# A change to a kernel

A Trainium2 kernel in raw Bass. Each change is traced through the code before it is run; then its result is given, and at the end why.

## The inputs

The reference program's inputs, by name, type and shape:

~~~text
x: float32 [8, 192, 48, 48]
L0_conv_in_proj_w: float32 [768, 192]
L0_conv_conv_w: float32 [384, 1, 3, 3]
L0_conv_conv_b: float32 [384]
L0_conv_x_proj_w: float32 [4, 44, 384]
L0_conv_dt_w: float32 [4, 384, 12]
L0_conv_dt_b: float32 [4, 384]
L0_conv_A_logs: float32 [1536, 16]
L0_conv_Ds: float32 [1536]
L0_conv_ln_w: float32 [384]
L0_conv_ln_b: float32 [384]
L0_conv_out_proj_w: float32 [192, 384]
L1_conv_w_qkv: float32 [576, 192]
L1_conv_b_qkv: float32 [576]
L1_conv_w_dw: float32 [576, 1, 3, 3]
L1_conv_b_dw: float32 [576]
L1_conv_w_proj: float32 [192, 192]
L1_conv_b_proj: float32 [192]
L1_conv_temperature: float32 [4, 1, 1]
~~~

## The kernel

This version passes the check below. Parts that the changes do not touch are left out, as marked.

~~~python
from contextlib import ExitStack
import numpy as np
import concourse.bass as bass
from concourse import mybir
F32 = mybir.dt.float32
BF16 = mybir.dt.bfloat16
ALU = mybir.AluOpType
ACT = mybir.ActivationFunctionType
ds = bass.ds
NB, C, H, W = 8, 192, 48, 48
L = H * W
CP = 96
CT = C // CP
DI = 384
J = DI // 128
K, N, R = 4, 16, 12
CH = 8 * W
NC = L // CH
# ... lines 19 to 23 left out
MT = L // 128
# ... lines 25 to 28 left out
U = 0
DTS = U + 2 * J * L
# ... lines 31 to 37 left out
DEL, DU, DBU, HB = (XS + i * JC for i in (0, 2, 4, 8))
SCAN_END = HB + NH * JC
STG = Y
HT = SCAN_END
CT_T = HT + JC
POOL_N = (0, 3, 6, 9)
TURN_N = (1, 4, 7, 10, 13)
DVE_N = tuple(i for i in range(N) if i not in POOL_N + TURN_N)
NP, ND, NT = len(POOL_N), len(DVE_N), 3 * len(TURN_N)
SUM_AT = {0: 3, 2: 4, 3: 6, 5: 7, 6: 9, 8: 10, 9: 12, 11: 13, 12: 14, 14: 16, 15: 17}
SUM_ORDER = tuple(sorted(SUM_AT, key=SUM_AT.get))
NS = len(SUM_ORDER)
ADD_AT = {5: 0, 8: 1, 11: 2}
DELTA_AT = {1: 0, 4: 1, 7: 2}
X_AT = {2: 0, 5: 1, 8: 2}
SOFT = ((3, "abs", 0), (4, "exp", 0), (5, "ln", 0), (6, "abs", 1), (7, "exp", 1), (8, "ln", 1),
        (9, "abs", 2), (10, "exp", 2), (11, "ln", 2))
SOFT_N = {(op, j): n + 1 for n, (i, op, j) in enumerate(SOFT)}
LN_AT = {i: j for i, op, j in SOFT if op == "ln"}
GM = 6
Z = 0
SQ = J * L
PADS = PAD + 4
V = 0
XP2 = V + PAIRS * L
XN1 = XP2 + 3 * PADS
AREA = SCAN_END + 2 * JC
X = AREA - CT * L
VT = X - MT * PAIRS * 128
KZ = VT - PAIRS * L
Q = KZ - PAIRS * L
PB = Q - 4 * QC
XPAD = J * L
XF = XPAD + PADS + 8
KS = XN1 + CT * L
SUMS = KS + 10 * MT
WQ = SUMS + 128
WPR = WQ + CT * QT * 128
XPAD2 = WPR + PAIRS * C + 4
# ... lines 77 to 82 stand in the diff
def build(nc, t, out):
    ctx = ExitStack()
    with ctx:
        def sb(name, shape, dt=F32):
            return ctx.enter_context(nc.sbuf_tensor(name, shape, dt))
        def sem(name):
            return ctx.enter_context(nc.semaphore(name))
        w_in = sb("w_in", [CP, CT, 2 * DI])
        w_xp = sb("w_xp", [128, J, 2, 128])
        w_dt = sb("w_dt", [128, K, DI])
        ident = sb("ident", [128, 128])
        a_neg = sb("a_neg", [128, J, K, N])
        d_skip = sb("d_skip", [128, J, K])
        d_sum = sb("d_sum", [128, J, 2])
        d_diag = sb("d_diag", [128, J, 128])
        w_cv = sb("w_cv", [128, J, 9])
        b_cv = sb("b_cv", [128, J])
        b_dt = sb("b_dt", [128, J, K])
        ln_w = sb("ln_w", [128, J])
        ln_b = sb("ln_b", [128, J])
        w_out = sb("w_out", [128, J, C])
        gmat = sb("gmat", [CP, CP])
        mean_m = sb("mean_m", [128, 128])
        b_qkv = sb("b_qkv", [128, QT])
        w_dw = sb("w_dw", [128, QT, 9])
        b_dw = sb("b_dw", [128, QT])
        b_pr = sb("b_pr", [CP, CT])
        t_q = sb("t_q", [128, PAIRS])
        t_all = sb("t_all", [128, HEADS])
        t_neg = sb("t_neg", [128, HEADS])
        hones = sb("hones", [128, 128])
        hind = sb("hind", [128, 2])
        ssel = sb("ssel", [128, 2])
        eps5 = sb("eps5", [128, 1])
        ntiny = sb("ntiny", [128, 1])
        stiny = sb("stiny", [128, 1])
        ones = sb("ones", [128, 1])
        ln_shift = sb("ln_shift", [128, 1])
        zeros = sb("zeros", [128, J])
# ... lines 122 to 139 left out
        ps = ctx.enter_context(nc.psum_tensor("ps", [128, 8, 512], F32))
        def ar(off, n, p0=0, p1=128):
            return area[p0:p1, off:off + n]
        u_v = ar(U, 2 * J * L).rearrange("p (o j l) -> p o j l", o=2, j=J)
        dts = ar(DTS, L)
        row_b = ar(ROWB, 2 * ROWS * CH).rearrange("p (s r l) -> p s r l", s=2, r=ROWS)
        row_c = ar(ROWC, 2 * ROWS * CH).rearrange("p (s r l) -> p s r l", s=2, r=ROWS)
        stage = ar(STG, 2 * L, 0, 4 * N).rearrange("p (o l) -> p o l", o=2)
# ... lines 148 to 153 left out
        c_t = ar(CT_T, 2 * MT * 32).rearrange("p (t n) -> p t n", n=32)
# ... lines 155 to 167 left out
        vt = ar(VT, PAIRS * MT * 128).rearrange("p (i m c) -> p i m c", i=PAIRS, m=MT)
        xp2 = [ar(XP2 + i * PADS, PAD).rearrange("p (h w) -> p h w", h=HP) for i in range(3)]
        kr = ar(KS, 2 * MT)
        kn = ar(KS + 2 * MT, PAIRS * 2 * MT).rearrange("p (i m) -> p i m", i=PAIRS)
        ksc = ar(KS + 6 * MT, PAIRS * 2 * MT).rearrange("p (i m) -> p i m", i=PAIRS)
# ... lines 173 to 202 left out
        xp_mm = sem("xp_mm")
        xp_ev = sem("xp_ev")
        xp_dv = sem("xp_dv")
# ... lines 206 to 209 left out
        da = sem("da")
        scan = sem("scan")
# ... lines 212 to 216 left out
        ct_mm = sem("ct_mm")
        ct_cp = sem("ct_cp")
# ... lines 219 to 225 left out
        dp_v = sem("dp_v")
# ... lines 227 to 260 left out
        loads = [
            (w_in[:], t["w_in"]), (w_xp[:], t["w_xp"]), (w_dt[:], t["w_dt"]),
# ... lines 263 to 265 left out
            (b_qkv[:], t["b_qkv"]), (w_dw[:], t["w_dw"]), (b_dw[:], t["b_dw"]),
            (b_pr[:], t["b_pr"]), (t_q[:], t["t_q"]), (t_all[:], t["t_all"]), (hones[:], t["hones"]),
            (hind[:], t["hind"]), (ssel[:], t["ssel"]),
        ]
        block = ctx.enter_context(nc.Block())
        def alone(e):
            e.sem_inc(passed, 1)
        def barrier(e, b, i):
            alone(e)
            e.drain().then_inc(phase, 1)
            e.wait_ge(phase, b * 8 + 4 * (i + 1))
        def wait_stored(e, b):
            e.wait_ge(stored, b * 16 + 16)
        def wait_conv(e, b, j):
            e.wait_ge(conv, b * 54 + (18 * j + 18))
        def wait_cv2(e, b, i):
            e.wait_ge(cv2, b * 108 + (18 * i + 18))
        def snap(e, v):
            return v if isinstance(v, int) else e.snap(v)
        def conv_taps(e, base, i, done, src, dst, w, bias):
            base = snap(e, base + 18 * i)
            acc = dst.rearrange("p (h w) -> p h w", h=H)
            for tap in range(9):
                dy, dx = divmod(tap, 3)
                for half in range(2):
                    r = H // 2 * half
                    a, x = acc[:, r:r + H // 2], src[:, r + dy:r + dy + H // 2, dx:dx + W]
                    if tap == 0:
                        e.tensor_scalar(a, x, w[:, i, 0:1], bias[:, i:i + 1], ALU.mult, ALU.add).then_inc(done, 1)
                    else:
                        e.wait_ge(done, base + (2 * tap - 1 + half))
                        e.scalar_tensor_tensor(out=a, in0=x, scalar=w[:, i, tap:tap + 1], in1=a,
                                               op0=ALU.mult, op1=ALU.add).then_inc(done, 1)
        def conv_qkv(e, b, i):
            p, kind = divmod(i, 3)
            e.wait_ge(qk_ev, b * 36 + (6 * i + 6 + 2))
            conv_taps(e, b * 108, i, cv2, xp2[i % 3], (v_v[:, p], q_v[:, p], kz[:, p])[kind], w_dw, b_dw)
        def copy_vt(e, b, p, g):
            n = (min(4 * g + 4, MT) - 4 * g) * 128
# ... lines 305 to 310 stand in the diff
            return u_v[:, 1, j].rearrange("p (w h) -> p w h", w=W), u_v[:, 0, j].rearrange("p (h w) -> p w h", h=H)
        def walk(e, body):
            order = [(k, c) for k in range(K) for c in range(NC)]
            for i, (k, c) in enumerate(order):
                body(k, c, c % 2, order[i - 1] if i else None, order[i + 1] if i + 1 < len(order) else None)
        def pos(k, c):
            return c * CH if k < 2 else (NC - 1) * CH - c * CH
        def rev(ap, k):
            return ap if k < 2 else ap[:, ::-1]
        def turn_at(m):
            for t, n in enumerate(TURN_N):
                if n + 1 <= m <= n + 3:
                    return n, 3 * t + m - n - 1, m - n - 1
            return None
        def ct_group(q):
            return q // 3, 8 * (q % 3), (8, 8, 2)[q % 3], (0, 1, 4, 5, 6, 7)[q]
        def y_chunk(k, c):
            if k % 2 == 0:
                return y_v[:, :, ds(pos(k, c), CH)]
            return y_v.rearrange("p j (h w) -> p j w h", h=H)[:, :, ds(c * 8 if k < 2 else (NC - 1) * 8 - c * 8, 8), :]
        def y_psum(k):
            p = ps[:, 5:8, 0:CH]
            return p if k % 2 == 0 else p.rearrange("p j (w h) -> p j w h", w=8)
        @block.sync
        def _(e):
            for dst, src in loads:
                e.dma_start(dst, src).then_inc(consts, 16)
            e.dma_start(xf, t["x"][0:1].rearrange("o (t p) l -> p (o t) l", p=CP)).then_inc(x_in, 16)
            def row_group(g, k, c, q, first, dst, landed):
                alone(e)
                e.dma_start(dst[:, q % 2], rows[k % 2:k % 2 + 1, 2 * N * (k // 2) + first + ROWS * q:
                                               2 * N * (k // 2) + first + ROWS * (q + 1), ds(pos(k, c), CH)]
                            .broadcast_to([128, ROWS, CH])).then_inc(landed[q % 2], 16)
            def b_group(g, k, c, q):
                e.wait_ge(dbus, g * 16 + (ROWS * q + ROWS))
                row_group(g, k, c, q, 0, row_b, b_in)
            def c_group(g, k, c, q):
                before = ROWS * ((q + 2) % 4) + ROWS
                e.wait_ge(hcp, g * NP + (NP * (q // 2) + sum(n < before for n in POOL_N)))
                alone(e)
                e.wait_ge(c_ps, g * ND + (ND * (q // 2) + sum(n < before for n in DVE_N)))
                row_group(g, k, c, q, N, row_c, c_in)
            def store_x(b, k, c):
                dst = xi_d[ds(b + 1, 1), k:k + 1].rearrange("o j p l -> p (o j l)")
                e.wait_ge(unit_ev, b * 2 * UC + c * 2 + (2 * NC * k + 1))
                alone(e)
# ... lines 357 to 359 left out
            def store_z(b, k, c):
                e.wait_ge(unit_ev, b * 2 * UC + c * 2 + (2 * NC * k + 2))
                alone(e)
                e.dma_start(z_d[ds(b + 1, 1), k:k + 1].rearrange("o j p l -> p (o j l)")[:, ds(c * CH, CH)], z_st[:])\
                    .then_inc(z_out, 16)
            def load_x(b, k, c):
                e.wait_ge(unit_mm, b * 2 * UC + c * 2 + (2 * NC * k + 2))
                alone(e)
                e.dma_start(xz[:], xn_d[ds(b + 1, 1)].rearrange("o p t l -> p (o t) l")[:, :, ds(c * CH, CH)])\
                    .then_inc(xz_in, 16)
            def scan_rows(b):
                e.wait_ge(xn_out, b * 16 + 16)
                alone(e)
                e.wait_ge(xp_dv, b * 12 + 3)
                alone(e)
                e.dma_start(rows[0][:, 0:CH], stage[:, 0, 0:CH]).then_inc(rows_out[0], 16)
                e.wait_ge(rows_out[0], b * 32 + 16)
                alone(e)
                b_group(e.snap(b * 24), 0, 0, 0)
                e.wait_ge(xp_dv, b * 12 + 8)
                alone(e)
                e.dma_start(rows[0][:, CH:L], stage[:, 0, CH:L]).then_inc(rows_out[0], 16)
                def body(k, c, par, last, nxt):
                    g = e.snap(b * 24 + (c + k * NC))
                    for q in range(4):
                        if q == 1 and last and last[0] < UK:
                            store_x(b, *last)
                            store_z(b, *last)
                        if q == 1 and k < UK:
                            load_x(b, k, c)
                        if q == 1 and k == UK and last[0] < UK:
                            e.wait_ge(dp_u, b * 24 + UC)
                            alone(e)
                            e.wait_ge(z_out, b * 16 * UC + 16)
                            alone(e)
# ... lines 395 to 397 left out
                        elif nxt:
                            if not last:
                                e.wait_ge(rows_out[0], b * 32 + 32)
                                alone(e)
                            if nxt[0] != k and nxt[0] == 1:
                                e.wait_ge(rows_out[1], b * 16 + 16)
                                alone(e)
                            b_group(g + 1, *nxt, 0)
                        c_group(g, k, c, q)
                        if q == 0 and not last:
                            e.wait_ge(xp_dv, b * 12 + 14)
                            alone(e)
                            e.dma_start(rows[1], stage[:, 1]).then_inc(rows_out[1], 16)
                walk(e, body)
            def image(b, nxt):
# ... lines 413 to 420 left out
                alone(e)
                e.dma_start(xn_d[ds(b + 2, 1)].rearrange("o p t l -> p (o t) l"), xf).then_inc(xn_out, 16)
                e.wait_ge(xi_out, b * 16 * UC + 16 * UC + 16)
                alone(e)
                e.wait_ge(n_mm, b * 14 + 14)
                alone(e)
                e.wait_ge(xi_top, 16)
                for j in range(J):
                    if j == 2:
                        e.wait_ge(conv, b * 54 + (54 + 18))
                        alone(e)
# ... lines 432 to 443 left out
            with e.Fori(0, NB - 2) as b:
                image(b, b + 2)
                alone(e)
            for b in range(NB - 2, NB):
                image(b, NB - 1)
                alone(e)
            e.wait_ge(stored, (NB + 1) * 16)
        @block.tensor
        def _(e):
            e.wait_ge(consts, 16 * len(loads))
            e.wait_ge(prepared, 13)
            def group_sum(n, step):
                e.wait_ge(gn_v, n * GN_OPS + (14 + 4 * step))
                e.matmul(ps[0:CP, 5, 8 * step:8 * step + CT], gmat[:], (gq[:], gmv[:, :, 0])[step == 0],
                         start=True, stop=True).then_inc(gn_p, 1)
            group_sum(0, 0)
            group_sum(0, 1)
            e.wait_ge(gn_v, GN_OPS)
            for j in range(J):
                if j:
                    e.wait_ge(in_ev, 3 * j)
                for q in range(3):
                    for s in range(2):
                        for k in range(CT):
                            m = e.matmul(ps[:, 2 * q + s, 0:CH], w_in[:, k, j * 128:(j + 1) * 128],
                                         xf[:, k, (2 * q + s) * CH:(2 * q + s + 1) * CH], start=k == 0, stop=k == CT - 1)
                    m.then_inc(in_mm, 1)
            e.wait_ge(in_ev, 9)
            for j in range(J):
                for c in range(NC):
                    e.wait_ge(z_ge, 6 * j + c + 1)
                    for k in range(CT):
                        m = e.matmul(ps[:, c, 0:CH], w_in[:, k, DI + j * 128:DI + (j + 1) * 128],
                                     xf[:, k, c * CH:(c + 1) * CH], start=k == 0, stop=k == CT - 1)
                    m.then_inc(z_mm, 1)
            e.wait_ge(z_ge, 24)
            group_sum(1, 0)
            group_sum(1, 1)
            e.wait_ge(gn_v, 2 * GN_OPS)
            def front(b):
                def x_proj(o, c):
                    if c == 0:
                        e.wait_ge(gel if o == 0 else uwh, b * 3 + 3)
# ... lines 487 to 494 stand in the diff
                    e.wait_ge(xp_ev, b * 12 + (6 * o + 8))
                    e.wait_ge(xp_dv, b * 12 + (6 * o + 8))
                    if o == 1:
                        e.wait_ge(dp_v, b * 72 + 3)
                    alone(e)
                    for q in range(3 * o, 3 * o + 3):
                        _, t0, n, bank = ct_group(q)
                        for i in range(n):
                            t = t0 + i
                            m = e.matmul(ps[:, bank, 64 * i:64 * i + 64], stage[:, o, t * 128:(t + 1) * 128],
                                         ident[0:4 * N, 0:4 * N], is_transpose=True)
                        m.then_inc(ct_mm, 1)
                for c in range(NC):
                    x_proj(0, c)
                    if c == 1:
                        e.wait_ge(xp_ev, b * 12 + 3)
                        e.wait_ge(x2s, b * 12 + 4)
                        for j in range(J):
                            e.matmul(ps[:, 5 + j, 0:CH], w_dt[64:128, 0, j * 128:(j + 1) * 128], dts[64:128, 0:CH],
                                     start=True, stop=True).then_inc(dp_mm, 1)
                for c in range(NC):
                    x_proj(1, c)
                    if c == 1:
                        turn_c(0)
                turn_c(1)
            def scan_phase(b):
                def delta_tile(k, c, j, bank=0):
                    e.matmul(ps[:, bank, 0:CH], w_dt[:, k, j * 128:(j + 1) * 128], dts[:, ds(pos(k, c), CH)],
                             start=True, stop=True).then_inc(dp_mm, 1)
                e.wait_ge(ct_cp, b * GM + GM)
                def turn(g, m):
                    n, at, tt = turn_at(m)
                    if tt == 0:
                        e.wait_ge(scan, g * 48 + (3 + 3 * n + 3))
                    e.wait_ge(turn_cp, g * NT + (NT + at))
                    for j in range(J):
                        i = e.matmul(ps[:, 0, j * 128:(j + 1) * 128], hb[:, n % NH, j, tt * 128:(tt + 1) * 128],
                                     ident[:], is_transpose=True)
                    i.then_inc(turn_mm, 1)
                def turned_sum(g, m):
                    n, at, tt = turn_at(m)
                    e.wait_ge(turn_cp, g * NT + (NT + at + 1))
                    for j in range(J):
                        i = e.matmul(ps[:, 5 + j, tt * 128:(tt + 1) * 128], ht[:, tt, j * 128:(j + 1) * 128], ident[:],
                                     start=False, stop=False)
                    i.then_inc(turn_sum, 1)
                def state_sum(g, i):
                    if i in POOL_N:
                        e.wait_ge(hcp, g * NP + (NP + POOL_N.index(i) + 1))
                    else:
                        e.wait_ge(hcs, g * ND + (1 + DVE_N.index(i) + 1))
                    for j in range(J):
                        if i == 0:
                            e.wait_ge(yev, g * 3 + (j + 1))
                        m = e.matmul(ps[:, 5 + j, 0:CH], ident[:], hb[:, i % NH, j], start=i == 0, stop=i == N - 1)
                    m.then_inc(ysum, 1)
                def slot(g, m):
                    for i in SUM_ORDER:
                        if SUM_AT[i] == m and i in POOL_N:
                            state_sum(g, i)
                    if turn_at(m):
                        turn(g, m)
                    if turn_at(m - 1):
                        turned_sum(g, m - 1)
                    for i in SUM_ORDER:
                        if SUM_AT[i] == m and i in DVE_N:
                            state_sum(g, i)
                def unit(k, h, gd, i):
                    e.wait_ge(hcs, gd + (1 + DVE_N.index((8, 12)[i]) + 1))
                    e.wait_ge(xz_in, h * 16 + 16)
                    for t in range(CT):
                        at = i * DI + k * 128
                        m = e.matmul(ps[:, 1, 0:CH], w_in[:, t, at:at + 128], xz[:, t], start=t == 0, stop=t == CT - 1)
                    m.then_inc(unit_mm, 1)
                def body(k, c, par, last, nxt):
                    g = e.snap(b * 24 + (c + k * NC))
                    gd = e.snap(g * ND)
                    h = e.snap(b * UC + (c + k * NC)) if k < UK else None
                    for m in range(N):
                        j = DELTA_AT.get(m) if nxt else None
                        if j is not None:
                            e.wait_ge(hcs, gd + (1, 2, 3)[j])
                            delta_tile(*nxt, j, 1)
                        if k < UK and m in UNIT_AT:
                            unit(k, h, gd, UNIT_AT.index(m))
                        if m < 2 and last:
                            slot(g - 1, N + m)
                        slot(g, m)
                        if m in ADD_AT:
                            j = ADD_AT[m]
                            if k == 0:
                                e.matmul(ps[:, 5 + j, 0:CH], d_diag[:, j], u_v[:, 0, j, ds(pos(k, c), CH)],
                                         start=False, stop=False)
                            else:
                                e.matmul(y_psum(k)[:, j], ident[:], y_chunk(k, c)[:, j], start=False, stop=False)
                walk(e, body)
                g = e.snap(b * 24 + 23)
                slot(g, N)
                slot(g, N + 1)
            def back(b):
                alone(e)
                with e.Fori(0, 3) as cc:
                    for s in range(2):
                        e.wait_ge(cen, b * 6 + cc * 2 + (s + 1))
                        for j in range(J):
                            m = e.matmul(ps[:, 6 + s, 0:CH], mean_m[:], y_v[:, j, ds(cc * 2 * CH + s * CH, CH)],
                                         start=j == 0, stop=j == J - 1)
                        m.then_inc(mu_mm, 1)
                def variance(c):
                    e.wait_ge(sqs, b * 6 + (c + 1))
                    e.wait_ge(nrm, b * 18 + (3 * c + 3))
                    for j in range(J):
                        m = e.matmul(ps[:, c % 2, 0:CH], mean_m[:], sq_v[:, j, c * CH:(c + 1) * CH],
                                     start=j == 0, stop=j == J - 1)
                    m.then_inc(var_mm, 1)
                def out_proj(c):
                    e.wait_ge(gate, b * 18 + (3 * c + 3))
                    for h in range(CT):
                        e.wait_ge(x1s, b * 12 + (2 * c + h + 1))
                        for j in range(J):
                            m = e.matmul(ps[0:CP, 2 + 2 * (c % 2) + h, 0:CH], w_out[:, j, h * CP:(h + 1) * CP],
                                         y_v[:, j, c * CH:(c + 1) * CH], start=j == 0, stop=j == J - 1)
                        m.then_inc(o_mm, 1)
                for c in range(NC):
                    variance(c)
                    if c >= 2:
                        out_proj(c - 2)
                out_proj(NC - 2)
                out_proj(NC - 1)
            def attention(b):
# ... lines 625 to 628 left out
                alone(e)
# ... lines 630 to 637 left out
                def transpose_v(p, g):
                    if g >= 2:
                        e.wait_ge(vt_ev, b * 10 + (5 * p + g - 1))
                    for m in range(4 * g, min(4 * g + 4, MT)):
# ... lines 642 to 651 left out
                def k_norms(p):
                    e.wait_ge(qsq, b * 4 + 2 * p + 2)
                    for m in range(MT):
# ... lines 655 to 662 left out
                for p in range(PAIRS):
# ... lines 664 to 700 left out
                    alone(e)
                    for c in range(3):
# ... lines 703 to 713 left out
                        def values(w):
# ... lines 715 to 718 left out
                            for s in range(2):
                                i = e.matmul(ps[64 * h:64 * h + 64, 6 + s, 0:CH], vt[:, p, m, 64 * h:64 * h + 64],
                                             pb[:, w % 4, s * CH:(s + 1) * CH], start=m == 0, stop=m == MT - 1)
                            i.then_inc(pv, 1)
                        scores(0)
                        for m in range(MT):
                            if m + 1 < MT:
# ... lines 726 to 749 left out
        def _(e):
# ... lines 751 to 767 left out
            for s, v in ((xp_dv, 2), (scan, 3), (hcs, 1), (yev, 3), (cen, 2), (x1s, 4), (x2s, 4), (nrm, 6), (stored, 16), (unit_mm, 2), (xi_out, 16),
# ... lines 769 to 773 left out
                    for i in range(6):
                        e.bn_stats(gst[:, k, i], x[:, k, i * CH:(i + 1) * CH]).then_inc(gn_v, 1)
            def groupnorm(n, q, x, xn):
                g = snap(e, n * GN_OPS)
                e.wait_ge(gn_v, g + 12)
                alone(e)
                for k in range(CT):
                    e.bn_aggr(gmv[:, k], gst[:, k].rearrange("p a c -> p (a c)")).then_inc(gn_v, 1)
                e.wait_ge(gn_v, g + 14)
                e.wait_ge(gn_p, n * 2 + 1)
                e.tensor_tensor(gdm[:], gmv[:, :, 0], ps[0:CP, 5, 0:CT], ALU.subtract).then_inc(gn_v, 1)
                e.tensor_copy(gmean[:], ps[0:CP, 5, 0:CT]).then_inc(gn_v, 1)
                e.wait_ge(gn_v, g + 16)
                e.tensor_tensor(gd2[:], gdm[:], gdm[:], ALU.mult).then_inc(gn_v, 1)
                e.wait_ge(gn_v, g + 17)
                e.tensor_tensor(gq[:], gd2[:], gmv[:, :, 1], ALU.add).then_inc(gn_v, 1)
                e.wait_ge(gn_a, n * 2 + 2)
                e.scalar_tensor_tensor(out=gnb[:, q], in0=gmean[:], scalar=-1.0, in1=grs[:, q],
                                       op0=ALU.mult, op1=ALU.mult).then_inc(gn_v, 1)
                e.wait_ge(gn_v, g + 19)
                for k in range(CT):
                    e.tensor_scalar(xn[:, k], x[:, k], grs[:, q, k:k + 1], gnb[:, q, k:k + 1],
                                    ALU.mult, ALU.add).then_inc(gn_v, 1)
            def conv_tiles(b, first=False):
                for j in range(J):
                    if first:
                        e.wait_ge(pad0, 3)
                        e.wait_ge(in_ev, 3 * j + 3)
                    else:
                        e.wait_ge(xi_in[j % 2], b * (16, 32)[j != 1] + (16 * (j // 2 + 1) - (16, 32)[j != 1]))
                    conv_taps(e, b * 54, j, conv, xpads[j % 2], u_v[:, 0, j], w_cv, b_cv)
            e.wait_ge(x_in, 16)
            channel_stats(xf)
            groupnorm(0, 0, xf, xf)
            conv_tiles(0, True)
            e.wait_ge(x_in, 32)
            channel_stats(xf)
            groupnorm(1, 0, xf, xf)
            def delta(g, par, j, bank=1):
# ... lines 813 to 851 stand in the diff
                    g16, g48, gd = e.snap(g * 16), e.snap(g * 48), e.snap(g * ND)
                    for i in range(N):
                        e.wait_ge(dbus, g16 + (8 + i + 1))
                        e.wait_ge(carry, g16 + (i + 13))
                        free, before = (i - NH) % N, i < NH
                        if free in TURN_N:
                            e.wait_ge(turn_mm, g * NT + ((NT, 0)[before] + 3 * TURN_N.index(free) + 3))
                        else:
                            e.wait_ge(ysum, g * NS + ((NS, 0)[before] + SUM_ORDER.index(free) + 1))
                        for j in range(J):
                            e.wait_ge(da, g48 + (3 * i + j + 1))
# ... lines 863 to 868 stand in the diff
                            times_c(g, i - 1)
                        if nxt and i in LN_AT:
                            delta(g + 1, 1 - par, LN_AT[i])
                def times_c(g, i):
                    if i not in DVE_N:
                        return
                    d = DVE_N.index(i)
                    e.wait_ge(scan, g * 48 + (3 + 3 * i + 3))
                    e.wait_ge(c_ps, g * ND + (ND + d + 1))
                    e.wait_ge(carry, g * 16 + (N + i + 1))
                    e.tensor_tensor(hb[:, i % NH], hb[:, i % NH], ps[:, 1:2, 0:CH].broadcast_to([128, J, CH]),
                                    ALU.mult).then_inc(hcs, 1)
                walk(e, body)
                times_c(e.snap(b * 24 + 23), N - 1)
            def back(b):
                alone(e)
                with e.Fori(0, 3) as cc:
                    for s in range(2):
                        o = y_v[:, :, ds(cc * 2 * CH + s * CH, CH)]
                        e.wait_ge(mu_mm, b * 6 + cc * 2 + (s + 1))
                        e.tensor_tensor(o, o, ps[:, 6 + s:7 + s, 0:CH].broadcast_to([128, J, CH]),
                                        ALU.subtract).then_inc(cen, 1)
                e.wait_ge(cen, b * 6 + 8)
                alone(e)
                def gated(c):
                    e.wait_ge(rsd, b * 12 + (2 * c + 2))
                    for j in range(J):
                        o = y_v[:, j, c * CH:(c + 1) * CH]
                        e.scalar_tensor_tensor(out=o, in0=o, scalar=ln_w[:, j:j + 1], in1=ps[:, c % 2, 0:CH],
                                               op0=ALU.mult, op1=ALU.mult).then_inc(nrm, 1)
                    e.wait_ge(z_ge, b * 3 + (24 + 3))
                    for j in range(J):
                        o = y_v[:, j, c * CH:(c + 1) * CH]
                        e.wait_ge(nrm, b * 18 + (6 + 3 * c + j + 1))
                        e.scalar_tensor_tensor(out=o, in0=o, scalar=ln_b[:, j:j + 1], in1=z_v[:, j, c * CH:(c + 1) * CH],
                                               op0=ALU.add, op1=ALU.mult).then_inc(gate, 1)
                def residual(c):
                    for h in range(CT):
                        xo = x_v[:, h, c * CH:(c + 1) * CH]
# ... lines 908 to 984 left out
        def _(e):
            e.wait_ge(consts, 16 * len(loads))
            e.activation(a_neg[:], a_neg[:], ACT.Exp).then_inc(exp_a, 1)
            for s, v in ((z_ge, 6), (qk_ev, 2), (ex, 3), (o_ev, 1), (xp_ev, 2), (c_ps, ND)):
                e.sem_inc(s, v)
            e.wait_ge(prepared, 13)
            def group_std(n, q):
                e.wait_ge(gn_p, n * 2 + 2)
                e.activation(glog[:], ps[0:CP, 5, 8:8 + CT], ACT.Ln, bias=eps5[0:CP]).then_inc(gn_a, 1)
                e.wait_ge(gn_a, n * 2 + 1)
                e.activation(grs[:, q], glog[:], ACT.Exp, scale=-0.5).then_inc(gn_a, 1)
            def pad_tile(j):
                for q in range(3):
                    e.wait_ge(in_mm, j * 3 + (q + 1))
                    e.activation(xpads[j % 2][:, 16 * q + 1:16 * q + 17, 1:1 + W].rearrange("p (a h) w -> p a h w", a=2),
                                 ps[:, 2 * q:2 * q + 2, 0:CH].rearrange("p a (h w) -> p a h w", w=W),
                                 ACT.Copy).then_inc(in_ev, 1)
            e.preload_act_table_set("natural_log_exp_and_others")
            group_std(0, 0)
            for j in range(J):
                if j == 2:
                    wait_conv(e, 0, 0)
                pad_tile(j)
            for j in range(J):
                for c in range(NC):
                    e.wait_ge(z_mm, 6 * j + c + 1)
                    e.activation(z_first[:, j, c * CH:(c + 1) * CH], ps[:, c, 0:CH], ACT.Copy).then_inc(z_ge, 1)
            group_std(1, 0)
            def softplus(g, par, k, op, j, bank=1, h=None):
                x, y = dlt[:, par, j], du[:, par, j]
                if op == "x":
                    e.wait_ge(dp_mm, g * 3 + (j + 1))
                    e.activation(x, ps[:, bank, 0:CH], ACT.Identity, bias=b_dt[:, j, k:k + 1]).then_inc(dp_rd, 1)
                elif op == "abs":
                    e.wait_ge(dp_rd, g * 3 + (j + 1))
                    e.activation(y, x, ACT.Abs).then_inc(dp_a, 1)
                elif op == "exp":
                    e.wait_ge(dp_a, g * 9 + SOFT_N["abs", j])
                    e.activation(y, y, ACT.Exp, scale=-1.0).then_inc(dp_a, 1)
                else:
                    e.wait_ge(dp_a, g * 9 + SOFT_N["exp", j])
                    if bank == 1 and j < 2:
                        e.wait_ge(dp_rd, g * 3 + (j + 2))
                    if bank == 1 and j == 2:
                        e.wait_ge(hcs, g * ND + (1 + DVE_N.index(8) + 1 - ND))
# ... lines 1030 to 1040 stand in the diff
                    wait_conv(e, b, j)
                    e.activation(u_v[:, 0, j], u_v[:, 0, j], ACT.Gelu).then_inc(gel, 1)
                e.preload_act_table_set("natural_log_exp_and_others")
# ... lines 1044 to 1059 stand in the diff
                    e.activation(hst[:, i], src, ACT.Copy).then_inc(carry, 1)
                def c_copy(g, i, nxt, h=None):
                    if i not in DVE_N:
                        return
                    if nxt and i == 2:
                        e.wait_ge(dp_rd, g * 3 + (3 + 1))
                    if h is not None and i == 14:
                        e.wait_ge(unit_ev, h * 2 + 2)
                    if nxt and i in (5, 8, 11):
                        e.wait_ge(dp_v, g * 3 + (3 + (i - 2) // 3))
                    d = DVE_N.index(i)
                    q = i // ROWS
                    e.wait_ge(c_in[q % 2], g * 32 + (16 * (q // 2) + 16))
                    e.wait_ge(hcs, g * ND + (d + 1))
                    e.activation(ps[:, 1, 0:CH], row_c[:, q % 2, i % ROWS], ACT.Copy).then_inc(c_ps, 1)
                def turned_product(g, k, c, m):
                    n, at, tt = turn_at(m)
                    t = c * 3 if k < 2 else (NC - 1) * 3 - c * 3
                    e.wait_ge(turn_mm, g * NT + (NT + at + 1))
                    e.wait_ge(turn_sum, g * NT + (NT + at - 2))
                    e.activation(ht[:, tt], ps[:, 0, 0:CH], ACT.Copy,
                                 scale=c_t[:, ds(t + (k % 2 * MT + tt), 1), k // 2 * N + n]).then_inc(turn_cp, 1)
                def unit_out(h, i):
                    e.wait_ge(unit_mm, h * 2 + (2 + i + 1))
                    e.wait_ge(xi_out if i == 0 else z_out, h * 16 + 16)
                    if i == 0:
                        e.activation(x_st[:, 1:9, 1:1 + W], ps[:, 1, 0:CH].rearrange("p (h w) -> p h w", w=W),
                                     ACT.Copy).then_inc(unit_ev, 1)
                    else:
                        e.activation(z_st[:], ps[:, 1, 0:CH], ACT.Copy).then_inc(unit_ev, 1)
                def store_y(g, k, c, j):
# ... lines 1091 to 1098 stand in the diff
                    h = e.snap(b * UC + (c + k * NC)) if k < UK else None
                    e.wait_ge(dp_v, g * 3 + 3)
                    for i in range(N):
                        if nxt and i == 3:
                            e.wait_ge(dbus, g16 + 8)
                        for j in range(J):
# ... lines 1105 to 1110 stand in the diff
                                store_y(g - 1, *last, j + 1)
                            if j == 1 and i < 2 and last:
                                turned_product(g - 1, *last, N - 1 + i)
                            elif j == 1 and turn_at(i - 1):
                                turned_product(g, k, c, i - 1)
                        if i == 0 and last:
                            hold_state(*last, N - 1)
                            c_copy(g - 1, N - 1, None)
                        if i >= 1:
                            hold_state(k, c, i - 1)
                        if k < UK and i - 1 in UNIT_AT:
                            unit_out(h, UNIT_AT.index(i - 1))
                        if nxt and i in LN_AT:
                            softplus(g + 1, 1 - par, nxt[0], "ln", LN_AT[i], h=h if i == 11 else None)
                        if i >= 1:
                            c_copy(g, i - 1, nxt, h)
                        if i == 2 and last:
                            if k == 0:
                                e.wait_ge(rows_out[0], b * 32 + 32)
                                e.wait_ge(rows_out[1], b * 16 + 16)
                            store_y(g - 1, *last, 0)
                        if nxt:
                            for at, op, j in SOFT:
                                if at == i and op != "ln":
                                    softplus(g + 1, 1 - par, nxt[0], op, j)
                walk(e, body)
                e.wait_ge(scan, b * 1152 + (1152 + 3))
                hold_state(K - 1, NC - 1, N - 1)
                g = e.snap(b * 24 + 23)
                c_copy(g, N - 1, None)
                turned_product(g, K - 1, NC - 1, N - 1)
                turned_product(g, K - 1, NC - 1, N)
                for j in range(J):
                    store_y(g, K - 1, NC - 1, j)
            def back(b):
                alone(e)
                e.preload_act_table_set("gelu_and_others")
                e.wait_ge(z_in, b * 16 + 16)
                for j in range(J):
# ... lines 1150 to 1162 left out
            def attention(b):
                group_std(b * 2 + 2, 1)
                def pad_qkv(i):
                    if i >= 3:
                        wait_cv2(e, b, i - 3)
                    alone(e)
# ... lines 1169 to 1192 left out
                def k_norms(p):
                    e.wait_ge(n_mm, b * 14 + (7 * p + 7))
                    root(ps[:, 2, 0:2 * MT], kn[:, p], ksc[:, p], ksc[:, p], k_ac, b * 6 + 3 * p)
                for p in range(PAIRS):
# ... lines 1197 to 1224 left out
                    alone(e)
                    for c in range(3):
                        turn = e.snap(b * 6 + (c + 3 * p))
                        base = e.snap(turn * 36)
                        for w in range(2 * MT):
# ... lines 1230 to 1235 left out
                        e.wait_ge(pv, base + (2 * MT + 4))
                        e.activation(q_v[:, p, ds(c * QC, QC)].rearrange("p (s l) -> p s l", s=2),
                                     ps[:, 6:8, 0:CH], ACT.Copy).then_inc(o_ev, 1)
# ... lines 1239 to 1248 left out
        def _(e):
# ... lines 1250 to 1261 left out
            def front(b):
                e.wait_ge(xn_out, b * 16 + 16)
                alone(e)
                o, u = column_copy(e, b, 1)
                e.tensor_tensor(o, u, ones[:, 0:1, None].broadcast_to([128, W, H]), ALU.mult).then_inc(uwh, 1)
            def scan_phase(b):
                def delta_u(g, par, k, c):
                    e.wait_ge(dp_v, g * 3 + 3)
                    e.tensor_tensor(du[:, par], dlt[:, par], u_v[:, k % 2, :, ds(pos(k, c), CH)], ALU.mult)\
# ... lines 1271 to 1290 left out
                def body(k, c, par, last, nxt):
# ... lines 1292 to 1306 left out
            def back(b):
                alone(e)
            def attention(b):
                alone(e)
# ... lines 1311 to 1323 left out
def layouts(i):
# ... lines 1325 to 1335 left out
    w_xp = np.zeros((2, 128, DI), f)
    w_dt = np.zeros((K, 128, DI), f)
    for k in range(K):
        a = k // 2
        w_xp[k % 2, 32 * a:32 * a + 2 * N] = xp[k, R:]
        w_xp[k % 2, 64 + 32 * a:64 + 32 * a + R] = xp[k, :R]
# ... lines 1342 to 1358 left out
    return {
        "x": i["x"].reshape(NB, C, L),
        "w_in": np.moveaxis(i["L0_conv_in_proj_w"].T.reshape(CT, CP, 2 * DI), 0, 1),
        "w_xp": col(np.moveaxis(w_xp, 2, 0)),
# ... lines 1363 to 1390 left out
~~~

## The check

Each version is built for the chip and then run in the instruction-level simulator with its race detector on. The run must end, and the outputs must be finite and agree with the reference within bounds. A version can fail by a data race, a semaphore race, a deadlock, NaN or inf, wrong values, a read of memory that it has not written, or a refusal by the build. The simulator fills memory that was never written with NaN and refuses most reads of bytes that still belong to an earlier tile.

## Change 1, to the kernel above

~~~diff
--- before.py
+++ after.py
@@ -77,6 +77,8 @@
 UK = 3
 UC = UK * NC
 UNIT_AT = (10, 14)
+LATE_ROWS = {(0, 2): 2, (1, 0): 3, (1, 2): 4, (2, 0): 5}
+LATE_STAGE = {(0, 0): 3, (0, 2): 4, (1, 0): 5}
 assert WQ >= ROWB and XPAD2 + PADS <= Y
 assert XN1 + CT * L <= Q and XF + CT * L <= PB and STG + 2 * L <= XS
 assert XF >= XPAD + L and XPAD == XP2 + L
@@ -305,6 +307,8 @@
             e.wait_ge(vt_mm, b * 10 + (5 * p + g + 1))
             e.activation(vt[:, p, 4 * g:min(4 * g + 4, MT)],
                          ps[:, 3 + g % 2, 0:n].rearrange("p (m c) -> p m c", c=128), ACT.Copy).then_inc(vt_ev, 1)
+        def xp_bank(o, c):
+            return 6 + c % 2 if o == 1 and c >= 2 else 2 * o + c % 2
         def column_copy(e, b, j):
             wait_conv(e, b, J - 1)
             e.wait_ge(gel, b * 3 + (j + 1))
@@ -487,8 +491,11 @@
                     if o == 0 or c >= 2:
                         e.wait_ge(xp_ev, b * 12 + (6 * o + c + 1))
                         e.wait_ge(xp_dv, b * 12 + (6 * o + c + 1))
+                    if o == 1 and c == 2:
+                        alone(e)
+                        e.wait_ge(dp_v, b * 72 + 3)
                     for j in range(J):
-                        m = e.matmul(ps[:, 2 * o + c % 2, 0:CH], w_xp[:, j, o], u_v[:, o, j, c * CH:(c + 1) * CH],
+                        m = e.matmul(ps[:, xp_bank(o, c), 0:CH], w_xp[:, j, o], u_v[:, o, j, c * CH:(c + 1) * CH],
                                      start=j == 0, stop=j == J - 1)
                     m.then_inc(xp_mm, 1)
                 def turn_c(o):
@@ -813,39 +820,37 @@
                 e.wait_ge(dp_a, g * 9 + SOFT_N["ln", j])
                 e.scalar_tensor_tensor(out=dlt[:, par, j], in0=dlt[:, par, j], scalar=0.0, in1=ps[:, bank, 0:CH],
                                        op0=ALU.max, op1=ALU.add).then_inc(dp_v, 1)
+            def stage_rows(b, o, c):
+                e.wait_ge(xp_mm, b * 12 + (6 * o + c + 1))
+                e.tensor_copy(stage[:, o, c * CH:(c + 1) * CH], ps[0:4 * N, xp_bank(o, c), 0:CH]).then_inc(xp_dv, 1)
+            def c_columns(b, q):
+                o, t0, n, bank = ct_group(q)
+                e.wait_ge(ct_mm, b * GM + (q + 1))
+                for a in range(2):
+                    m = e.tensor_copy(c_t[:, o * MT + t0:o * MT + t0 + n, N * a:N * a + N],
+                                      ps[:, bank, 0:64 * n].rearrange("p (t r) -> p t r", r=4 * N)
+                                      [:, :, 2 * N * a + N:2 * N * a + 2 * N])
+                m.then_inc(ct_cp, 1)
             def front(b):
                 def by_columns(j):
                     o, u = column_copy(e, b, j)
                     e.tensor_copy(o, u).then_inc(uwh, 1)
-                def stage_rows(o, c):
-                    e.wait_ge(xp_mm, b * 12 + (6 * o + c + 1))
-                    e.tensor_copy(stage[:, o, c * CH:(c + 1) * CH], ps[0:4 * N, 2 * o + c % 2, 0:CH]).then_inc(xp_dv, 1)
-                def c_columns(o):
-                    for q in range(3 * o, 3 * o + 3):
-                        _, t0, n, bank = ct_group(q)
-                        e.wait_ge(ct_mm, b * GM + (q + 1))
-                        for a in range(2):
-                            m = e.tensor_copy(c_t[:, o * MT + t0:o * MT + t0 + n, N * a:N * a + N],
-                                              ps[:, bank, 0:64 * n].rearrange("p (t r) -> p t r", r=4 * N)
-                                              [:, :, 2 * N * a + N:2 * N * a + 2 * N])
-                        m.then_inc(ct_cp, 1)
                 e.wait_ge(xn_out, b * 16 + 16)
                 alone(e)
                 by_columns(0)
-                stage_rows(0, 0)
+                stage_rows(b, 0, 0)
                 by_columns(2)
                 for c in range(1, NC):
-                    stage_rows(0, c)
+                    stage_rows(b, 0, c)
                 for j in range(J):
                     delta(e.snap(b * 24), 0, j, 5 + j)
-                stage_rows(1, 0)
-                stage_rows(1, 1)
+                stage_rows(b, 1, 0)
+                stage_rows(b, 1, 1)
                 wait_stored(e, b)
                 alone(e)
-                c_columns(0)
-                for c in range(2, NC):
-                    stage_rows(1, c)
-                c_columns(1)
+                for q in range(3):
+                    c_columns(b, q)
+                stage_rows(b, 1, 2)
             def scan_phase(b):
                 def body(k, c, par, last, nxt):
                     g = e.snap(b * 24 + (c + k * NC))
@@ -863,6 +868,10 @@
                             e.tensor_tensor_scan(rev(hb[:, i % NH, j], k), rev(ps[:, 2 + j, 0:CH], k),
                                                  rev(dbu[:, i % NH, j], k), hst[:, i, j:j + 1],
                                                  ALU.mult, ALU.add).then_inc(scan, 1)
+                            if not last and (i, j) in LATE_STAGE:
+                                stage_rows(b, 1, LATE_STAGE[i, j])
+                            if not last and i == 2:
+                                c_columns(b, 3 + j)
                         if i == 0 and last:
                             times_c(g - 1, N - 1)
                         if i >= 1:
@@ -1030,11 +1039,11 @@
                     if h is not None:
                         e.wait_ge(unit_ev, h * 2 + 1)
                     e.activation(ps[:, bank, 0:CH], y, ACT.Ln, bias=1.0).then_inc(dp_a, 1)
+            def dt_rows(b, o, c):
+                e.wait_ge(xp_mm, b * 12 + (6 * o + c + 1))
+                e.activation(dts[64 - 64 * o:128 - 64 * o, c * CH:(c + 1) * CH], ps[64:128, xp_bank(o, c), 0:CH],
+                             ACT.Copy).then_inc(xp_ev, 1)
             def front(b):
-                def dt_rows(o, c):
-                    e.wait_ge(xp_mm, b * 12 + (6 * o + c + 1))
-                    e.activation(dts[64 - 64 * o:128 - 64 * o, c * CH:(c + 1) * CH], ps[64:128, 2 * o + c % 2, 0:CH],
-                                 ACT.Copy).then_inc(xp_ev, 1)
                 alone(e)
                 e.preload_act_table_set("gelu_and_others")
                 for j in range(J):
@@ -1044,16 +1053,16 @@
                 g0 = e.snap(b * 24)
                 e.wait_ge(z_out, b * 16 * UC + 16)
                 e.wait_ge(xn_out, b * 16 + 16)
-                dt_rows(0, 0)
-                dt_rows(0, 1)
+                dt_rows(b, 0, 0)
+                dt_rows(b, 0, 1)
                 for j in range(J):
                     softplus(g0, 0, 0, "x", j, 5 + j)
                 for n, (_, op, j) in enumerate(SOFT):
                     if n % 2 == 0 and n < 8:
-                        dt_rows(0, 2 + n // 2)
+                        dt_rows(b, 0, 2 + n // 2)
                     softplus(g0, 0, 0, op, j, 5 + j)
-                for c in range(NC):
-                    dt_rows(1, c)
+                dt_rows(b, 1, 0)
+                dt_rows(b, 1, 1)
             def scan_phase(b):
                 def hold_state(k, c, i):
                     src = zeros[:] if isinstance(c, int) and c == NC - 1 else hb[:, i % NH, :, CH - 1 if k < 2 else 0]
@@ -1091,8 +1100,8 @@
                     e.wait_ge(ysum, g * NS + 2 * NS)
                     e.wait_ge(turn_sum, g * NT + 2 * NT)
                     e.activation(y_chunk(k, c)[:, j], y_psum(k)[:, j], ACT.Copy).then_inc(yev, 1)
-                e.wait_ge(xp_dv, b * 12 + 14)
-                e.wait_ge(ct_cp, b * GM + GM)
+                e.wait_ge(xp_dv, b * 12 + 10)
+                e.wait_ge(ct_cp, b * GM + 3)
                 def body(k, c, par, last, nxt):
                     g = e.snap(b * 24 + (c + k * NC))
                     g16, g48 = e.snap(g * 16), e.snap(g * 48)
@@ -1105,6 +1114,10 @@
                             e.wait_ge(scan, g48 + (3 * i + j + 1))
                             e.activation(ps[:, 2 + j, 0:CH], dlt[:, par, j], ACT.Exp,
                                          scale=a_neg[:, j, k, i:i + 1]).then_inc(da, 1)
+                            if not last and (i, j) in LATE_ROWS:
+                                dt_rows(b, 1, LATE_ROWS[i, j])
+                            if not last and (i, j) == (2, 2):
+                                e.wait_ge(ct_cp, b * GM + GM)
                             if nxt and j == 0 and i in X_AT:
                                 softplus(g + 1, 1 - par, nxt[0], "x", X_AT[i])
                             if j < 2 and i == 3 and last:
~~~

### Trace

1. Hunks, in diff order.
- Constants: `LATE_ROWS` and `LATE_STAGE`, keyed by (i, j), name chunks c = 2..5 and 3..5 of direction o = 1.
- `xp_bank`: banks 6 and 7 for o = 1, c >= 2; otherwise `2 * o + c % 2` as before.
- Tensor `x_proj`: a new wait `dp_v >= b*72+3` at (1, 2), and the output bank comes from `xp_bank`.
- Vector: `stage_rows` and `c_columns` leave `front`. `front` now stages (1, 0..2) and copies groups q = 0..2. The other staging and groups 3..5 go into the first scan body, under `if not last`.
- Scalar `dt_rows`: of o = 1, only c = 0 and 1 stay in `front`; c = 2..5 go into the first scan body.
- Scalar scan entry: `xp_dv` 14 becomes 10, and `ct_cp` 6 becomes 3. The full `ct_cp` wait moves to (2, 2).

2. Bank reuse by `x_proj`, with b = 0. `xp_ev` and `xp_dv` both start at 2. (1, 2) goes to bank 6 and (1, 3) to bank 7.
Do the delta tiles of chunk 0, in banks 5..7, still live there? Those matmuls count `dp_mm`. Their last reader is `delta`, which increments `dp_v` three times in the Vector `front`. The added `e.wait_ge(dp_v, b * 72 + 3)` covers all three.
(1, 4) reuses bank 6 and waits for 11, which is 2 + 6 + 3, so (1, 2) is evacuated by both engines. (1, 5) waits for 12, so (1, 3) is evacuated. This closes.

3. `turn_c(1)` writes banks 5, 6 and 7. It waits for `xp_ev` and `xp_dv` at 14, which is 2 + 12, so every evacuation has landed. `turn_c(0)` uses banks 0, 1 and 4 and waits for 8, so the o = 0 readers are finished. No bank conflict arises there.

4. Banks 2..4 at scan entry. Scalar writes `ps[:, 2 + j, 0:CH]`.
- Bank 4 holds group q = 2. `ct_cp >= 3` means that Vector has copied it.
- Banks 2 and 3 hold `x_proj` (1, 0) and (1, 1). `xp_dv >= 10` means that Vector has read both.

Are Scalar's own reads of banks 2 and 3 ordered before its exp writes? The old `ct_cp >= 6` implied `xp_ev >= 14` through `turn_c(1)`. The new value 3 comes through `turn_c(0)`, which implies only `xp_ev >= 8`, the o = 0 reads.
The remaining order for a read followed by a write is Scalar's own queue. The Trainium skill states that this queue is strict FIFO, but it does not say that a later write waits for an earlier read there.
The code guards similar cases, for example the `dp_rd` wait in `c_copy` at i == 2. This stays open as a weak point.

5. The interleaving of late rows in the first body (k = 0, c = 0, last = None, nxt = (0, 1)), for b = 0. `scan` starts at 3, so exp (i, j) needs scan (i-1, j), and scan (i, j) needs exp (i, j).
- Scalar after exp (0, 2) runs `dt_rows(1, 2)`. It needs `x_proj` (1, 2), which needs `xp_ev` 9, met by `dt_rows(1, 0)`.
- Vector after scan (0, 0) runs `stage_rows(1, 3)`. It needs `xp_ev` 10, met by `dt_rows(1, 1)`.
- Vector after scan (0, 2) runs `stage_rows(1, 4)`. It needs `xp_ev` 11, from `dt_rows(1, 2)`, which follows exp (0, 2) only.
- Scalar after exp (1, 0) runs `dt_rows(1, 3)`. Vector after scan (1, 0) runs `stage_rows(1, 5)`, needing `xp_ev` 12 and `xp_dv` 12, both supplied.
- Scalar after exp (1, 2) runs `dt_rows(1, 4)`, and after exp (2, 0) runs `dt_rows(1, 5)`.

With these `xp_ev` and `xp_dv` reach 14. The row traffic has no cycle of its own.

6. The transposes in the same body. `turn_c(1)` can start once `dt_rows(1, 5)` is done at Scalar (2, 0). Vector runs `c_columns(b, 3 + j)` after scan (2, j):
- after scan (2, 0), q = 3, `ct_cp` becomes 4;
- after scan (2, 1), q = 4, `ct_cp` becomes 5;
- after scan (2, 2), q = 5, `ct_cp` becomes 6.

Each scan first waits for its exp: `e.wait_ge(da, g48 + (3 * i + j + 1))`. Scan (2, 1) needs `da >= 8` and scan (2, 2) needs `da >= 9`. Scalar's own wait for 6 stands after exp (2, 2), so that wait alone makes no cycle.

7. Who else waits for `ct_cp`? Tensor, at the head of its `scan_phase`: `e.wait_ge(ct_cp, b * GM + GM)`, which the diff leaves alone. GM is 6. Tensor therefore issues nothing of `scan_phase` until Vector has finished `c_columns(b, 5)`, after scan (2, 2) of the first body. Does any engine need a Tensor result of that phase before scan (2, 2)?

8. Scalar at i = 2, j = 0 issues exp (2, 0), then `dt_rows(b, 1, 5)`, then meets `if nxt and j == 0 and i in X_AT:`. `X_AT` has key 2 with value 0 and nxt is (0, 1), so `softplus(g + 1, ..., "x", 0)` runs. Its first line is `e.wait_ge(dp_mm, g * 3 + (j + 1))` with the argument g = 1, so `dp_mm >= 4`.
What has raised `dp_mm` so far? The `front` matmuls raised it by 3. Could it start higher? The `front` call `softplus(g0, 0, 0, "x", j, 5 + j)` waits for 1, 2 and 3 for those same three tiles, so the counts match a start of zero. The printed lists of starting increments do not name `dp_mm`.
The fourth increment is `delta_tile(*nxt, j, 1)` at m = 1 in Tensor's `scan_phase` body, behind the wait of step 7.

9. The cycle, with b = 0 values:
- Scalar stands at (2, 0) with `dp_mm` at 3, needing 4. Exp (2, 1) and exp (2, 2) come after it.
- Vector finishes scan (2, 0) and `c_columns(b, 3)`, with `ct_cp` at 4, then stands at scan (2, 1) with `da` at 7, needing 8.
- Tensor stands at `scan_phase` with `ct_cp` at 4, needing 6.

Each waits for the next, and every queue is in program order on the waits. Could another engine raise `ct_cp` or `da`? The printed increments are only Vector's `m.then_inc(ct_cp, 1)` and Scalar's exp. In the old order all six groups were copied in Vector's `front`, before any scan, so Tensor's wait could be met. The stop follows on every schedule.

10. The remaining places. `c_t` is read by `turned_product`, first at m = 2 and so at i = 3, after Scalar's (2, 2) wait, so all columns would be written. `stage` row 1 goes out only after `xp_dv >= 14`. `dts` chunk (0, 1) of o = 0 is written in `front`. Nothing further is found in these.

11. Ranking. The three-engine cycle Scalar `dp_mm`, Tensor `ct_cp`, Vector `da` is certain in the first image's first scan chunk. The queue-only ordering in step 4 is met earlier, but it is a fault only if a same-engine read then write counts as unordered, which the Trainium skill does not say. The forecast is a hang, with a reported race on banks 2 and 3 as the lesser possibility.

Verdict before the run: it deadlocks (chance of passing: 3 in 100).

### Result

The version failed with a data race.

~~~text
RaceCondition: Single-core race (core 0)
WRITE(ps) without proper synchronization with prior op READ(ps) which is Activation instruction #54, but this WRITE is only synchronized with Activation instructions through #53.
Prior Instruction I-24178 : ACT Activation wait:S[xp_mm]>=R[Activation_tmp_24175] out=[dt.float32@area_set+13824:[[45312, 64], [1, 384]]] in=[dt.float32@ps_set+263168:[[4096, 64], [1, 384]], 0, 1, 0] func=ActivationFunctionType.Copy  update:S[xp_ev]++1
Current Instruction I-24197 : ACT Activation wait:S[scan]>=R[Activation_tmp_24194] out=[dt.float32@ps_set+1024:[[4096, 128], [1, 384]]] in=[dt.float32@area_set+29184:[[45312, 128], [1, 384]], 0, dt.float32@a_neg_set:[[192, 128], [1, 1]], 0] func=ActivationFunctionType.Exp  update:S[da]++1
~~~

## Trying a fix

Step 4 left this open: Activation #54 is `dt_rows(b, 1, 0)`, reading bank 2 (263168 = 64 * 4096 + 1024), and the exp at 1024 is ordered only through #53. Scalar must wait for `xp_ev` 10, covering bank 3 too. Step 9's cycle needs Tensor's full `ct_cp` wait moved to m == 3.

~~~diff
--- before.py
+++ after.py
@@ -529,5 +529,5 @@
                     e.matmul(ps[:, bank, 0:CH], w_dt[:, k, j * 128:(j + 1) * 128], dts[:, ds(pos(k, c), CH)],
                              start=True, stop=True).then_inc(dp_mm, 1)
-                e.wait_ge(ct_cp, b * GM + GM)
+                e.wait_ge(ct_cp, b * GM + 3)
                 def turn(g, m):
                     n, at, tt = turn_at(m)
@@ -587,4 +587,6 @@
                         if m < 2 and last:
                             slot(g - 1, N + m)
+                        if not last and m == 3:
+                            e.wait_ge(ct_cp, b * GM + GM)
                         slot(g, m)
                         if m in ADD_AT:
@@ -1101,4 +1103,5 @@
                     e.wait_ge(turn_sum, g * NT + 2 * NT)
                     e.activation(y_chunk(k, c)[:, j], y_psum(k)[:, j], ACT.Copy).then_inc(yev, 1)
+                e.wait_ge(xp_ev, b * 12 + 10)
                 e.wait_ge(xp_dv, b * 12 + 10)
                 e.wait_ge(ct_cp, b * GM + 3)
~~~

`xp_ev` is 2 + 6 + 2 = 10 when `front` ends, so the wait covers both reads and can be met. With three groups copied, banks 0 and 1 are free for `turn` and `delta_tile`, which releases Scalar at (2, 0). The first write to banks 5..7 is `state_sum` at m == 3, behind the full wait. The remaining risk is an aliased use in left-out lines of data now written late; it looks small. Chance of passing: 85 in 100.

The patched version passed the check.

The pass confirms that the patched version has neither the reported race nor a stop at the cycle of steps 7 to 9; it was not run on a chip. The patch cures both faults. Scalar now waits for its own two reads before the first exp, while the late staging, row and column work stays inside the first scan body. No hunk ran alone, so none is proven separately.

## Why change 1 failed

The deciding rule comes from the message: a write by Scalar after its own read of the same bytes needs a wait or an explicit drain here, and queue order does not supply it. Before the change, `ct_cp >= GM` led through `turn_c(1)` to `xp_ev >= 14`, which covered the reads of banks 2 and 3.

The second rule is that a wait must not ask for work that stands, in program order, behind a result the waiting engine has yet to give. Tensor's full `ct_cp` wait stood ahead of the `delta_tile` that Scalar needed first.

The Trainium skill calls ScalarE's queue strict FIFO and says that back-to-back ACTIVATEs overlap by about 93 ns. The reported pair is not back-to-back, since `dt_rows(b, 1, 1)` stands between the read and the exp. Whether the pair does harm on a chip is unclear.

The trace in hindsight. Step 4 found the exact pair, counted `xp_ev >= 8`, then ended "This stays open as a weak point"; step 11 ranked it below the hang although exp (0, 0) comes before (2, 0). What was assumed is that Scalar's queue order might satisfy the checker.

Printed code pointed the other way: `c_copy` has `e.wait_ge(dp_rd, g * 3 + (3 + 1))`, Scalar waiting for its own read of bank 1 before its own write of bank 1. Step 4 cited that line and drew no conclusion. It also omitted the `dp_v` path, which reaches Scalar's last softplus `ln` but still stops before this read.

The cycle of steps 7 to 9 holds on recount, but no run showed it, because the race came first. The patched version lacks it: Tensor enters at three copied groups, issues the `delta_tile` at m = 1, and waits for `GM` only at m == 3, before a state sum first reuses bank 5.

To carry over. When a change lowers a wait threshold, list every earlier read and write that the old value covered transitively, including those by the waiting engine itself, and check that a remaining wait still orders each one that conflicts with what that engine does next. When it moves work later, check that every wait left unchanged can still be met.
